# A change to a kernel

A Trainium2 kernel in raw Bass. Each change is traced through the code before it is run; then its result is given, and at the end why.

## The inputs

From the reference program:

~~~python
kernel_name = 'mk_seq_preln_d1_jaxref_r8_34f60e'
_drawn_inputs = setup_inputs
def setup_inputs(seed: int=0):
    np.random.seed(seed)
    _w = jnp.asarray
    def _L0_attn_setup():
        import jax, jax.numpy as jnp
        import numpy as np
        EPS = 1e-05
        NUM_HEADS = 16
        FEATURE_DIM = 16
        CHUNK = 64
        def _phi(x):
            f = x.shape[-1]
            return (x[..., :, None] * x[..., None, :]).reshape(*x.shape[:-1], f * f)
        key = jax.random.key(seed)
        ks = jax.random.split(key, 5)
        b, l, d = (4, 256, 128)
        h, f = (NUM_HEADS, FEATURE_DIM)
        hd = d // h
        scale = 0.02
        return {'hidden_states': jax.random.normal(ks[0], (b, l, d), jnp.float32), 'Wq': jax.random.normal(ks[1], (d, h * f), jnp.float32) * scale, 'Wk': jax.random.normal(ks[2], (d, h * f), jnp.float32) * scale, 'Wv': jax.random.normal(ks[3], (d, h * hd), jnp.float32) * scale, 'Wo': jax.random.normal(ks[4], (h * hd, d), jnp.float32) * scale}
    _L0_attn_in = _L0_attn_setup()
    def _L0_ffn_setup():
        import jax, jax.numpy as jnp
        import numpy as np
        B, S, D, E, K = (4, 256, 128, 8, 2)
        H = 4 * D
        key = jax.random.key(seed)
        ks = jax.random.split(key, 4)
        sc = lambda n: 1.0 / np.sqrt(n)
        return {'x': jax.random.normal(ks[0], (B, S, D), jnp.float32), 'gate_w': jax.random.normal(ks[1], (D, E), jnp.float32) * sc(D), 'gate_b': jnp.zeros((E,), jnp.float32), 'w1': jax.random.normal(ks[2], (E, D, H), jnp.float32) * sc(D), 'b1': jnp.zeros((E, H), jnp.float32), 'w2': jax.random.normal(ks[3], (E, H, D), jnp.float32) * sc(H), 'b2': jnp.zeros((E, D), jnp.float32)}
    _L0_ffn_in = _L0_ffn_setup()
    _d = {'L0_attn_hidden_states': _L0_attn_in['hidden_states'], 'L0_attn_Wq': _L0_attn_in['Wq'], 'L0_attn_Wk': _L0_attn_in['Wk'], 'L0_attn_Wv': _L0_attn_in['Wv'], 'L0_attn_Wo': _L0_attn_in['Wo'], 'L0_ffn_gate_w': _L0_ffn_in['gate_w'], 'L0_ffn_gate_b': _L0_ffn_in['gate_b'], 'L0_ffn_w1': _L0_ffn_in['w1'], 'L0_ffn_b1': _L0_ffn_in['b1'], 'L0_ffn_w2': _L0_ffn_in['w2'], 'L0_ffn_b2': _L0_ffn_in['b2']}
    _x0 = _d['L0_attn_hidden_states']
    _d['L0_attn_hidden_states'] = jax.random.normal(jax.random.fold_in(jax.random.key(seed), 1), (16, 256, 128), dtype=_x0.dtype)
    del _x0
    return _d
def setup_inputs(seed=0):
    import zlib
    import numpy as np
    out = dict(_drawn_inputs(seed))
    spreads = {'L0_ffn_gate_b': (0.0, 0.1), 'L0_ffn_b1': (0.0, 0.1), 'L0_ffn_b2': (0.0, 0.1)}
    factors = {}
    for name, (base, spread) in spreads.items():
        noise = np.random.default_rng([zlib.crc32(name.encode()), seed]).standard_normal(out[name].shape)
        drawn = base * np.exp(spread * noise) if base else spread * noise
        out[name] = jnp.asarray(drawn.astype(out[name].dtype))
    for name, factor in factors.items():
        out[name] = (out[name] * factor).astype(out[name].dtype)
    return out
~~~

## The kernel

This version passes the check below. Parts that the changes do not touch are left out, as marked.

~~~python
import numpy as np
import concourse.bass as bass
from concourse import mybir
from contextlib import ExitStack
class Turn:
    def __init__(self, n, lap, slot):
        self.n, self.lap, self.slot = n, lap, slot
def turn(offset, ring, total, lap=None):
    if lap is None:
        return Turn(offset, offset // ring, offset % ring) if 0 <= offset < total else None
    return Turn(lap * ring + offset, lap + offset // ring, offset % ring)
def after(engine, semaphore, count):
    if not (isinstance(count, int) and count <= 0):
        engine.wait_ge(semaphore, count)
def wait_apart(engine, semaphore, count, met):
    if not isinstance(count, int):
        count = engine.to_reg(count)
    engine.wait_ge(*met)
    engine.wait_ge(semaphore, count)
def attention_moe_kernel(nc, x, Wq, Wk, Wv, Wo, gate_w, gate_b, w1, b1, w2, b2, out):
    fp32 = mybir.dt.float32
    bf16 = mybir.dt.bfloat16
    i32 = mybir.dt.int32
    ALU = mybir.AluOpType
    ACT = mybir.ActivationFunctionType
    AX = mybir.AxisListType
    NB, L, D = x.shape
    P = 128
    NTK = L // P
    H, F, HD = 16, 16, 8
    E, _, FF = w1.shape
    FC = FF // P
    TOK = NB * L
    LN_EPS = 1e-5
    ATT_EPS = 1e-5
    TINY = 1e-30
    Q_SCALE = float(F) ** -0.5
    HG = P // F
    NG = H // HG
    PARTS = 3
    K_SLOTS = (0, 0, 0, 1, 1, 2)
    Q_SLOTS = (0, 1, 2, 0, 1, 0)
    SLOTS = len(K_SLOTS)
    KS = SLOTS * F
    GROUPS = 4
    GH = H // GROUPS
    STRIP = 32
    SUB = 16
    REGION = TOK + P
    ROWW = 2 * D + 4
    IDCOL = 2 * D
    NOWHERE = TOK
    TILES = TOK // P + E - 1
    RING = 4
    region = nc.dram_tensor("expert_rows", (E * REGION + P, ROWW), fp32, kind="Internal").ap()
    scratch = nc.dram_tensor("qk_parts", (2, 2, PARTS, H, F, L), bf16, kind="Internal").ap()
    ctx = ExitStack()
    with ctx:
        def sb(name, shape, dt=fp32):
            return ctx.enter_context(nc.sbuf_tensor(name, shape, dt))
        def sem(name):
            return ctx.enter_context(nc.semaphore(name))
# ... lines 63 to 73 left out
        before = sb("before", [P, P], bf16)
        ones = sb("ones", [P, P], bf16)
# ... lines 76 to 80 left out
        token = sb("token", [P, NTK])
        base = sb("base", [P, E])
# ... lines 83 to 103 left out
        row = [sb(f"row{i}", [P, NTK, ROWW]) for i in range(2)]
# ... lines 105 to 110 left out
        logit = sb("logit", [P, NTK, E])
        top = sb("top", [P, NTK])
        shifted = sb("shifted", [P, NTK, E])
        expo = sb("expo", [P, NTK, E])
        esum = sb("esum", [P, NTK])
        rsum = sb("rsum", [P, NTK])
        score = sb("score", [P, NTK, E])
        gap = sb("gap", [P, NTK, E, E])
        ahead = sb("ahead", [P, NTK, E, E])
        rank = sb("rank", [P, NTK, E])
        key0 = sb("key0", [P, NTK, E])
        key = sb("key", [P, NTK, E])
        chosen = sb("chosen", [P, NTK])
        onehot = sb("onehot", [P, NTK, E], bf16)
        picked = sb("picked", [P, NTK, E])
        weight = sb("weight", [P, NTK])
        place = sb("place", [P, NTK, E])
        placed = sb("placed", [P, NTK, E])
        nth = sb("nth", [P, NTK])
        slot_i = [sb(f"slot_i{i}", [P, NTK], i32) for i in range(2)]
        count = sb("count", [1, E])
        count_i = sb("count_i", [1, E], i32)
        ntile_f = sb("ntile_f", [1, E])
        ntile_i = sb("ntile_i", [1, E], i32)
        cum = [sb(f"cum{i}", [1, E]) for i in range(4)]
        passed = sb("passed", [1, TILES, E])
# ... lines 137 to 141 left out
        t_row = sb("t_row", [1, TILES])
        row_i = sb("row_i", [1, TILES], i32)
        expert_i = sb("expert_i", [1, TILES], i32)
        xr = [sb(f"xr{i}", [P, ROWW]) for i in range(RING)]
        xwT = [sb(f"xwT{i}", [P, P]) for i in range(2)]
        hb = [sb(f"hb{i}", [P, FF]) for i in range(2)]
        hT = [sb(f"hT{i}", [P, FF]) for i in range(2)]
        x2b = [sb(f"x2b{i}", [P, D]) for i in range(2)]
        token_of = [sb(f"token_of{i}", [P, 1], i32) for i in range(RING)]
        y_sb = [sb(f"y_sb{i}", [P, D]) for i in range(RING)]
        bank = [ctx.enter_context(nc.psum_tensor(f"bank{i}", [P, 512], fp32)) for i in range(8)]
        score_bank = bank[0:3]
        av_bank = bank[3:5]
        p5, p6, p7 = bank[5], bank[6], bank[7]
        up_bank = bank[0:2]
        xw_bank = bank[2]
        hT_bank = bank[3:5]
        down_bank = bank[5:7]
        attn_w = sem("attn_w")
        moe_w = sem("moe_w")
        pads_in = sem("pads_in")
        pool_const = sem("pool_const")
        pool_step = sem("pool_step")
        dve_const = sem("dve_const")
        x_ln_in = [sem(f"x_ln_in{i}") for i in range(2)]
        x_res_in = [sem(f"x_res_in{i}") for i in range(2)]
# ... lines 168 to 186 left out
        av_done = sem("av_done")
        u_ready = sem("u_ready")
        tu_done = sem("tu_done")
        den_step = sem("den_step")
# ... lines 191 to 193 left out
        wo_done = sem("wo_done")
        x2_ready = sem("x2_ready")
        ln2_step = sem("ln2_step")
        ln2_stats = sem("ln2_stats")
        ln2_var = sem("ln2_var")
        ln2_rstd = sem("ln2_rstd")
        x2n_ready = sem("x2n_ready")
        tx_done = sem("tx_done")
        x2nT_ready = sem("x2nT_ready")
        gate_done = sem("gate_done")
        logit_ready = sem("logit_ready")
        gap_ready = sem("gap_ready")
        shifted_ready = sem("shifted_ready")
        expo_ready = sem("expo_ready")
        route_step = sem("route_step")
        onehot_ready = sem("onehot_ready")
        prefix_done = sem("prefix_done")
        prefix_read = sem("prefix_read")
        row_ready = sem("row_ready")
        rows_out = [sem(f"rows_out{i}") for i in range(2)]
        table_step = sem("table_step")
        counts_ready = sem("counts_ready")
        table_ready = sem("table_ready")
        xr_in = [sem(f"xr_in{i}") for i in range(RING)]
        xwt_done = sem("xwt_done")
        xwT_ready = sem("xwT_ready")
        up_done = sem("up_done")
        hb_ready = sem("hb_ready")
        ht_done = sem("ht_done")
        hT_ready = sem("hT_ready")
        down_done = sem("down_done")
        x2b_ready = sem("x2b_ready")
        y_ready = sem("y_ready")
        y_out = [sem(f"y_out{i}") for i in range(RING)]
        ROUTE_STEPS = 15
        consts = (pool_const, 2)
        ATTN_WEIGHTS = 6 * 16
        MOE_WEIGHTS = 4 * 16
        PERIODS = NB + 5
        LOOP_FROM, LOOP_LAPS = 5, (NB - 7) // 2
        def periods(engine, period):
            def item_at(p, lap=None):
                return lambda lag, total=NB: turn(p - lag, 2, total, lap)
            for p in range(-1, LOOP_FROM):
                period(item_at(p))
            with engine.Fori(0, LOOP_LAPS) as lap:
                for p in range(LOOP_FROM, LOOP_FROM + 2):
                    period(item_at(p, lap))
            for p in range(LOOP_FROM + 2 * LOOP_LAPS, PERIODS):
                period(item_at(p))
        def upto(count):
            return min(count, NB) if isinstance(count, int) else count
        def steps(engine, step):
            def item_at(s, lap=None):
                return lambda lag: turn(s - lag, RING, TILES, lap)
# ... lines 249 to 258 left out
        def _(sp):
# ... lines 260 to 267 left out
            def load_x(b):
                after(sp, xn_ready, b.n - 1)
                sp.dma_start(x_ln[b.slot][:, :, :], x_tiles(b)).then_inc(x_ln_in[b.slot], 16)
            def load_residual(b):
                after(sp, x2_ready, b.n - 1)
                sp.dma_start(x_res[b.slot][:, :, :], x_tiles(b)).then_inc(x_res_in[b.slot], 16)
            def x_tiles(b):
                return x[bass.ds(b.n, 1)].rearrange("a (j p) d -> p (a j) d", p=P)
            def store_parts(b, o):
                wait_apart(sp, low_ready[o], b.n + 1, consts)
                if o == 0:
                    after(sp, stack_in[b.slot], 16 * 2 * SLOTS * b.lap)
                sp.dma_start(scratch[b.slot, o].rearrange("a (g h) f t -> (h f) a g t", g=NG),
                             parts[o][b.slot][:, :, :].rearrange("p a (g t) -> p a g t", g=NG)
                             ).then_inc(parts_out[b.slot], 16)
# ... lines 283 to 287 left out
            def period(at):
                if (b := at(1)):
                    load_stacks(b)
                if (b := at(-2)):
                    load_x(b)
                if (b := at(3)):
                    load_residual(b)
                if (b := at(0)):
                    store_parts(b, 0)
                    store_parts(b, 1)
# ... lines 298 to 300 left out
            for e in range(E):
                n = sp.value_load(count_i[0:1, e:e + 1], min_val=0, max_val=TOK)
                sp.dma_start(region[bass.ds(n + e * REGION, P), :], pad_rows[:, :]).then_inc(pads_in, 16)
            for i in range(2):
                sp.wait_ge(rows_out[i], 16 * NTK * (NB // 2))
            sp.wait_ge(pads_in, 16 * (E + 1))
            sp.wait_ge(table_ready, 1)
            def load_tile(t):
                after(sp, xwt_done, t.n - RING + 1)
                after(sp, x2b_ready, t.n - RING + 1)
                at_row = sp.value_load(row_i[0:1, bass.ds(t.n, 1)], min_val=0, max_val=E * REGION)
                sp.dma_start(xr[t.slot][:, :], region[bass.ds(at_row, P), :]).then_inc(xr_in[t.slot], 16)
# ... lines 313 to 322 left out
        def _(act):
            act.wait_ge(pool_const, 1)
            act.dma_start(region[E * REGION:E * REGION + P, :], pad_rows[:, :]).then_inc(pads_in, 16)
            def load_experts(p):
                if p == 1:
# ... lines 328 to 338 left out
            def square(b, g):
                for k in range(3):
                    act.wait_ge(scored, 12 * b.n + 3 * g + k + 1)
                    if k == 0:
                        after(act, av_done, GROUPS * (b.n - 1) + g + 1)
                    nc.scalar.activation(scores[g][:, k, :, :].rearrange("p h t -> p (h t)"),
                                         score_bank[k][:, :], ACT.Square, scale=Q_SCALE).then_inc(squared, 1)
            def exponent(b):
                act.wait_ge(shifted_ready, b.n + 1)
                after(act, onehot_ready, b.n)
                nc.scalar.activation(expo[:, :, :], shifted[:, :, :], ACT.Exp).then_inc(expo_ready, 1)
            def copy_xnT(b):
                act.wait_ge(tn_done, b.n + 1)
                after(act, v_done, b.n - 1)
                nc.scalar.copy(xnT[b.slot][:, :], p6[:, 0:L]).then_inc(xnT_ready, 1)
            def high(b, o):
                act.wait_ge(proj_done[o], b.n + 1)
                after(act, parts_out[b.slot], 32 * b.lap)
                nc.scalar.copy(parts[o][b.slot][:, 0, :], (p6, p5)[o][:, :]).then_inc(high_ready[o], 1)
            def middle(b, o):
                act.wait_ge(rest_ready[o], b.n + 1)
                nc.scalar.copy(parts[o][b.slot][:, 1, :], rest[o][:, :]).then_inc(mid_ready[o], 1)
            def copy_u(b, g):
                act.wait_ge(av_done, GROUPS * b.n + 2 * g + 2)
                after(act, tu_done, b.n)
                nc.scalar.copy(u_sb[g][:, :], av_bank[g][:, 0:L]).then_inc(u_ready, 1)
            def copy_oT(b):
                act.wait_ge(to_done, b.n + 1)
                after(act, wo_done, b.n)
                nc.scalar.copy(oT[:, :], p7[:, 0:L]).then_inc(oT_ready, 1)
            def copy_x2nT(b):
                act.wait_ge(tx_done, b.n + 1)
                after(act, gate_done, b.n)
                nc.scalar.copy(x2nT[:, :], p6[:, 0:L]).then_inc(x2nT_ready, 1)
            def period(at):
                new, core, late, tail, route, nxt = at(0), at(2), at(3), at(4), at(5), at(-1)
                if core:
                    square(core, 0)
                if new:
                    high(new, 0)
                if route:
                    exponent(route)
                if core:
                    square(core, 1)
                if new:
                    middle(new, 0)
                    high(new, 1)
                if late:
                    copy_u(late, 1)
                if core:
                    square(core, 2)
                if new:
                    middle(new, 1)
                if tail:
                    copy_x2nT(tail)
                if core:
                    square(core, 3)
                if nxt:
                    copy_xnT(nxt)
                if late:
                    copy_oT(late)
                if core:
                    copy_u(core, 0)
                if new and isinstance(new.n, int):
                    load_experts(new.n)
# ... lines 404 to 412 left out
            def copy_xwT(t):
                act.wait_ge(xwt_done, t.n + 1)
                after(act, up_done, t.n - 1)
                nc.scalar.copy(xwT[t.slot % 2][:, :], xw_bank[:, 0:P]).then_inc(xwT_ready, 1)
# ... lines 417 to 419 left out
        def _(pool):
            nc.gpsimd.memset(pad_rows[:, :], 0.0).then_inc(pool_step, 1)
            nc.gpsimd.memset(ident[:, :], 0.0)
            nc.gpsimd.memset(before[:, :], 1.0)
            nc.gpsimd.memset(ones[:, :], 1.0)
            nc.gpsimd.memset(minus_half[:, :], -0.5)
            nc.gpsimd.memset(ties[:, :, :], -TINY)
            nc.gpsimd.memset(base[:, :], -float(REGION)).then_inc(pool_step, 1)
            pool.wait_ge(pool_step, 2)
            nc.gpsimd.memset(pad_rows[:, IDCOL:IDCOL + 1].bitcast(i32), NOWHERE).then_inc(pool_const, 1)
            nc.gpsimd.affine_select(out=ident[:, :], in_=ident[:, :], compare_op=ALU.not_equal, fill=1.0,
                                    base=0, pattern=[[-1, P]], channel_multiplier=1)
# ... lines 432 to 436 left out
            nc.gpsimd.iota(tile_i[:, :], pattern=[[1, TILES]], base=0, channel_multiplier=0)
            nc.gpsimd.iota(token_i[:, :], pattern=[[P, NTK]], base=0, channel_multiplier=1).then_inc(pool_step, 1)
            pool.wait_ge(pool_step, 3)
            nc.gpsimd.tensor_copy(number1[:, :], number1_i[:, :])
            nc.gpsimd.tensor_copy(tile_no[:, :], tile_i[:, :])
            nc.gpsimd.tensor_copy(token[:, :], token_i[:, :]).then_inc(pool_const, 1)
            def mask(b, g):
                for k, of in ((0, 1), (2, 3)):
                    wait_apart(pool, squared, 12 * b.n + 3 * g + of, consts)
                    nc.gpsimd.affine_select(out=scores[g][:, k, :, :], in_=scores[g][:, k, :, :],
                                            compare_op=ALU.is_ge, fill=0.0, base=0,
                                            pattern=[[0, GH], [1, P]], channel_multiplier=-1).then_inc(masked, 1)
            def reciprocal_root(b, mv, ve, rstd, stats, var, done):
                wait_apart(pool, stats, b.n + 1, consts)
                nc.gpsimd.tensor_scalar_add(ve[:, :], mv[:, :, 1], LN_EPS).then_inc(var, 1)
                pool.wait_ge(var, b.n + 1)
                nc.gpsimd.tensor_tensor(rstd[:, :], ve[:, :], minus_half[:, :], ALU.pow).then_inc(done, 1)
            def compare(b):
                pool.wait_ge(logit_ready, b.n + 1)
                after(pool, onehot_ready, b.n)
                for j in range(NTK):
                    last = nc.gpsimd.tensor_tensor(gap[:, j, :, :], logit[:, j, :].unsqueeze(1).broadcast_to([P, E, E]),
                                                   logit[:, j, :].unsqueeze(2).broadcast_to([P, E, E]), ALU.subtract)
                last.then_inc(gap_ready, 1)
            def scatter(b):
                wait_apart(pool, row_ready, b.n + 1, consts)
                for j in range(NTK):
                    nc.gpsimd.indirect_dma_start(
                        out=region, out_offset=bass.IndirectOffsetOnAxis(ap=slot_i[b.slot][:, j:j + 1], axis=0),
                        in_=row[b.slot][:, j, :], in_offset=None).then_inc(rows_out[b.slot], 16)
            def norm1(b):
                reciprocal_root(b, mv1, ve1, rstd1, ln1_stats, ln1_var, ln1_rstd)
            def period(at):
                core, tail, route, nxt = at(2), at(4), at(5), at(-1)
                if core:
                    mask(core, 0)
                if route:
                    compare(route)
                if tail:
                    reciprocal_root(tail, mv2, ve2, rstd2, ln2_stats, ln2_var, ln2_rstd)
                if nxt:
                    norm1(nxt)
                if core:
                    mask(core, 1)
                    mask(core, 2)
                if route:
                    scatter(route)
                if core:
                    mask(core, 3)
# ... lines 486 to 488 left out
            def add_bias(t):
# ... lines 490 to 496 left out
                nc.gpsimd.tensor_copy(token_of[t.slot][:, :],
                                      xr[t.slot][:, IDCOL:IDCOL + 1].bitcast(i32)).then_inc(x2b_ready, 1)
            def scatter_out(t):
                wait_apart(pool, y_ready, t.n + 1, consts)
                nc.gpsimd.indirect_dma_start(
                    out=out.rearrange("b l d -> (b l) d"),
                    out_offset=bass.IndirectOffsetOnAxis(ap=token_of[t.slot][:, 0:1], axis=0),
                    in_=y_sb[t.slot][:, :], in_offset=None,
                    bounds_check=TOK - 1, oob_is_err=False).then_inc(y_out[t.slot], 16)
            def step(at):
                if (t := at(0)):
                    add_bias(t)
                if (t := at(2)):
                    scatter_out(t)
            steps(pool, step)
        @block.vector
        def _(dve):
            for i in range(2):
                nc.vector.memset(v_ext[i][:, :, :, :, :], 0.0)
                nc.vector.memset(row[i][:, :, :], 0.0).then_inc(dve_const, 1)
            dve.wait_ge(dve_const, 2)
            for i in range(2):
# ... lines 519 to 529 left out
            def norm1_stats(b):
                dve.wait_ge(x_ln_in[b.slot], 16 * (b.lap + 1))
                norm_stats(b, x_ln[b.slot], stats1, mv1, ln1_step, ln1_stats)
            def norm1_apply(b):
                dve.wait_ge(ln1_rstd, b.n + 1)
                after(dve, tn_done, b.n)
                for j in range(NTK):
                    ins = nc.vector.tensor_scalar(xn[:, j, :], x_ln[b.slot][:, j, :], mv1[:, j, 0:1],
                                                  rstd1[:, j:j + 1], ALU.subtract, ALU.mult)
                ins.then_inc(xn_ready, 1)
            def split(b, o):
                dve.wait_ge(high_ready[o], b.n + 1)
                nc.vector.tensor_tensor(rest[o][:, :], (p6, p5)[o][:, :], parts[o][b.slot][:, 0, :],
                                        ALU.subtract).then_inc(rest_ready[o], 1)
            def low(b, o):
                dve.wait_ge(mid_ready[o], b.n + 1)
                nc.vector.tensor_tensor(parts[o][b.slot][:, 2, :], rest[o][:, :], parts[o][b.slot][:, 1, :],
                                        ALU.subtract).then_inc(low_ready[o], 1)
            def place_v(b):
                dve.wait_ge(v_done, b.n + 1)
                after(dve, av_done, GROUPS * (b.n - 1))
                for r in range(2):
                    ins = nc.vector.tensor_copy(
                        v_ext[b.slot][:, :, r, :, SUB * r:SUB * r + HD],
                        p5[:, 0:NTK * H * HD].rearrange("p (j x r d) -> p j x r d", j=NTK, r=2, d=HD)[:, :, :, r, :])
                ins.then_inc(v_ready, 1)
            def divide(b):
                dve.wait_ge(tu_done, b.n + 1)
                heads = p5[:, :].rearrange("p (j h w) -> p j h w", h=HG, w=SUB)
                nc.vector.tensor_scalar_add(den[:, :, :], heads[:, :, :, HD], ATT_EPS).then_inc(den_step, 1)
                dve.wait_ge(den_step, 2 * b.n + 1)
                nc.vector.reciprocal(rden[:, :, :], den[:, :, :]).then_inc(den_step, 1)
                dve.wait_ge(den_step, 2 * b.n + 2)
                after(dve, to_done, b.n)
                nc.vector.tensor_tensor(o_sb[:, :, :, :].rearrange("p j g (h d) -> p (j g) h d", d=HD),
                                        heads[:, :, :, 0:HD],
                                        rden[:, :, :].unsqueeze(3).broadcast_to([P, NG * NTK, HG, HD]),
                                        ALU.mult).then_inc(o_ready, 1)
            def residual(b):
                dve.wait_ge(wo_done, b.n + 1)
                dve.wait_ge(x_res_in[b.slot], 16 * (b.lap + 1))
                after(dve, rows_out[b.slot], 16 * NTK * b.lap)
                nc.vector.tensor_tensor(row[b.slot][:, :, D:2 * D],
                                        p7[:, 0:NTK * D].rearrange("p (j d) -> p j d", j=NTK),
                                        x_res[b.slot][:, :, :], ALU.add).then_inc(x2_ready, 1)
                dve.wait_ge(x2_ready, b.n + 1)
                norm_stats(b, row[b.slot][:, :, D:2 * D], stats2, mv2, ln2_step, ln2_stats)
            def norm2_apply(b):
                dve.wait_ge(ln2_rstd, b.n + 1)
                after(dve, tx_done, b.n - 1)
                for j in range(NTK):
                    ins = nc.vector.tensor_scalar(x2n[b.slot][:, j, :], row[b.slot][:, j, D:2 * D],
                                                  mv2[:, j, 0:1], rstd2[:, j:j + 1], ALU.subtract, ALU.mult)
                ins.then_inc(x2n_ready, 1)
            def wide(ap):
                return ap.unsqueeze(2).broadcast_to([P, NTK, E])
            def shared(ap):
                return ap.unsqueeze(1).broadcast_to([P, NTK, E])
            def route_logits(b):
                dve.wait_ge(gate_done, b.n + 1)
                nc.vector.tensor_tensor(logit[:, :, :], p7[:, 0:NTK * E].rearrange("p (j e) -> p j e", j=NTK),
                                        shared(gb_sb[:, :]), ALU.add).then_inc(logit_ready, 1)
                dve.wait_ge(logit_ready, b.n + 1)
                nc.vector.reduce_max(top[:, :], logit[:, :, :], AX.X).then_inc(route_step, 1)
                dve.wait_ge(route_step, ROUTE_STEPS * b.n + 1)
                nc.vector.tensor_tensor(shifted[:, :, :], logit[:, :, :], wide(top[:, :]),
                                        ALU.subtract).then_inc(shifted_ready, 1)
            def stepped(b, k, ins):
                ins.then_inc(route_step, 1)
                dve.wait_ge(route_step, ROUTE_STEPS * b.n + k)
            def route_choice(b):
                dve.wait_ge(expo_ready, b.n + 1)
                stepped(b, 2, nc.vector.reduce_sum(esum[:, :], expo[:, :, :], AX.X))
                stepped(b, 3, nc.vector.reciprocal(rsum[:, :], esum[:, :]))
                stepped(b, 4, nc.vector.tensor_tensor(score[:, :, :], expo[:, :, :], wide(rsum[:, :]), ALU.mult))
                stepped(b, 5, nc.vector.scalar_tensor_tensor(out=key0[:, :, :], in0=score[:, :, :], scalar=0.0,
                                                          in1=shared(number1[:, :]), op0=ALU.is_gt, op1=ALU.mult))
                dve.wait_ge(gap_ready, b.n + 1)
                stepped(b, 6, nc.vector.tensor_tensor(ahead[:, :, :, :], gap[:, :, :, :],
                                                   ties[:, :, :].unsqueeze(1).broadcast_to([P, NTK, E, E]),
                                                   ALU.is_ge))
                stepped(b, 7, nc.vector.reduce_sum(rank[:, :, :], ahead[:, :, :, :], AX.X))
                stepped(b, 8, nc.vector.scalar_tensor_tensor(out=key[:, :, :], in0=rank[:, :, :], scalar=1.5,
                                                          in1=key0[:, :, :], op0=ALU.is_lt, op1=ALU.mult))
                stepped(b, 9, nc.vector.reduce_max(chosen[:, :], key[:, :, :], AX.X))
                after(dve, prefix_done, b.n)
                nc.vector.tensor_tensor(onehot[:, :, :], key[:, :, :], wide(chosen[:, :]),
                                        ALU.is_equal).then_inc(onehot_ready, 1)
            def route_row(b):
                dve.wait_ge(onehot_ready, b.n + 1)
                stepped(b, 10, nc.vector.tensor_tensor(picked[:, :, :], onehot[:, :, :], score[:, :, :], ALU.mult))
                stepped(b, 11, nc.vector.reduce_sum(weight[:, :], picked[:, :, :], AX.X))
                for j in range(NTK):
                    nc.vector.tensor_scalar(row[b.slot][:, j, 0:D], x2n[b.slot][:, j, :], weight[:, j:j + 1], None,
                                            ALU.mult)
                nc.vector.tensor_copy(row[b.slot][:, :, IDCOL].bitcast(i32), token[:, :])
                stepped(b, 12, nc.vector.tensor_scalar_add(token[:, :], token[:, :], float(L)))
            def route_place(b):
                dve.wait_ge(prefix_done, b.n + 1)
                nc.vector.tensor_tensor(place[:, :, :], p7[:, 0:NTK * E].rearrange("p (j e) -> p j e", j=NTK),
                                        shared(base[:, :]), ALU.add).then_inc(route_step, 1)
                dve.wait_ge(route_step, ROUTE_STEPS * b.n + 13)
                nc.vector.tensor_tensor(base[:, :], base[:, :], p7[:, NTK * E:(NTK + 1) * E],
                                        ALU.add).then_inc(prefix_read, 1)
                nc.vector.tensor_tensor(placed[:, :, :], onehot[:, :, :], place[:, :, :],
                                        ALU.mult).then_inc(route_step, 1)
                dve.wait_ge(route_step, ROUTE_STEPS * b.n + 14)
                nc.vector.reduce_sum(nth[:, :], placed[:, :, :], AX.X).then_inc(route_step, 1)
                dve.wait_ge(route_step, ROUTE_STEPS * b.n + 15)
                nc.vector.scalar_tensor_tensor(out=slot_i[b.slot][:, :], in0=chosen[:, :], scalar=float(REGION),
                                               in1=nth[:, :], op0=ALU.mult, op1=ALU.add).then_inc(row_ready, 1)
            def period(at):
                new, vb, late, tail, route, nxt = at(0), at(1), at(3), at(4), at(5), at(-1)
                if route:
                    route_logits(route)
                if new:
                    split(new, 0)
                if tail:
                    residual(tail)
                if nxt:
                    norm1_stats(nxt)
                if new:
                    low(new, 0)
                    split(new, 1)
                if tail:
                    norm2_apply(tail)
                if nxt:
                    norm1_apply(nxt)
                if new:
                    low(new, 1)
                if route:
                    route_choice(route)
                if late:
                    divide(late)
                if route:
                    route_row(route)
                    route_place(route)
                if vb:
                    place_v(vb)
            periods(dve, period)
            ts = [0]
            def tabled(ins):
                ts[0] += 1
                ins.then_inc(table_step, 1)
                dve.wait_ge(table_step, ts[0])
            dve.wait_ge(prefix_read, NB)
            tabled(nc.vector.tensor_scalar_add(count[:, :], base[0:1, :], float(REGION)))
            nc.vector.tensor_copy(count_i[:, :], count[:, :]).then_inc(counts_ready, 1)
            tabled(nc.vector.tensor_scalar(ntile_f[:, :], count[:, :], 1.0 / P,
                                            (P - 1) / P - 0.5 + 0.5 / P, ALU.mult, ALU.add))
            tabled(nc.vector.tensor_copy(ntile_i[:, :], ntile_f[:, :]))
            tabled(nc.vector.tensor_copy(cum[0][:, :], ntile_i[:, :]))
            for k in range(3):
                d = 1 << k
                nc.vector.tensor_copy(cum[k + 1][:, 0:d], cum[k][:, 0:d])
                tabled(nc.vector.tensor_tensor(cum[k + 1][:, d:E], cum[k][:, d:E], cum[k][:, 0:E - d], ALU.add))
            per_tile = cum[3][:, :].unsqueeze(1).broadcast_to([1, TILES, E])
            tabled(nc.vector.tensor_tensor(passed[:, :, :],
                                            tile_no[:, :].unsqueeze(2).broadcast_to([1, TILES, E]),
                                            per_tile, ALU.is_ge))
            nc.vector.reduce_sum(tile_e[:, :], passed[:, :, :], AX.X)
            tabled(nc.vector.tensor_tensor(passed_c[:, :, :], passed[:, :, :], per_tile, ALU.mult))
            tabled(nc.vector.reduce_max(first[:, :], passed_c[:, :, :], AX.X))
            nc.vector.tensor_tensor(local[:, :], tile_no[:, :], first[:, :], ALU.subtract)
            tabled(nc.vector.tensor_scalar(e_row[:, :], tile_e[:, :], float(REGION), None, ALU.mult))
            tabled(nc.vector.scalar_tensor_tensor(out=t_row[:, :], in0=local[:, :], scalar=float(P),
                                                   in1=e_row[:, :], op0=ALU.mult, op1=ALU.add))
            nc.vector.tensor_scalar(row_i[:, :], t_row[:, :], float(E * REGION), None, ALU.min)
            nc.vector.tensor_scalar(expert_i[:, :], tile_e[:, :], float(E - 1), None,
                                    ALU.min).then_inc(table_ready, 1)
            dve.wait_ge(table_ready, 1)
            dve.wait_ge(moe_w, MOE_WEIGHTS)
            def step(at):
                if (t := at(0)):
# ... lines 704 to 706 left out
                    nc.vector.tensor_tensor(hb[t.slot % 2][:, :], up_bank[t.slot % 2][:, :],
                                            b1_sb[:, bass.ds(e * FF, FF)], ALU.add).then_inc(hb_ready, 1)
                if (t := at(2)):
                    dve.wait_ge(down_done, t.n + 1)
                    dve.wait_ge(x2b_ready, t.n + 1)
                    after(dve, y_out[t.slot], 16 * t.lap)
                    nc.vector.tensor_tensor(y_sb[t.slot][:, :], down_bank[t.slot % 2][:, 0:D],
                                            x2b[t.slot % 2][:, :], ALU.add).then_inc(y_ready, 1)
            steps(dve, step)
        @block.tensor
        def _(pe):
            def mm(o, l, r, start=True, stop=True):
                return nc.tensor.matmul(o, lhsT=l, rhs=r, start=start, stop=stop)
            def transpose(o, i):
                return nc.tensor.transpose(o, i, ident[:, :])
            def score(b, g):
                if g == 0:
                    pe.wait_ge(stack_in[b.slot], 16 * 2 * SLOTS * (b.lap + 1))
                qs, ks = stack[0][b.slot], stack[1][b.slot]
                for k, (kt, qt) in enumerate(((0, 0), (0, 1), (1, 1))):
                    after(pe, squared, 12 * b.n + 3 * (g - 1) + k + 1)
                    for c in range(GH):
                        h = HG * (g // 2) + 2 * c + g % 2
                        last = mm(score_bank[k][:, c * P:(c + 1) * P], ks[:, h, kt * P:(kt + 1) * P],
                                  qs[:, h, qt * P:(qt + 1) * P])
                    last.then_inc(scored, 1)
            def weigh(b, g):
                gg, r = g // 2, g % 2
                pe.wait_ge(masked, 8 * b.n + 2 * g + 2)
                if g == 0:
                    pe.wait_ge(v_ready, b.n + 1)
                if r == 0:
                    after(pe, u_ready, 2 * (b.n - 1) + gg + 1)
                v = v_ext[b.slot]
                for c in range(GH):
                    mm(av_bank[gg][STRIP * c:STRIP * (c + 1), 0:L], v[:, 0, r, GH * gg + c, :],
                       scores[g][:, 0:2, c, :], start=r == 0, stop=False)
                for c in range(GH):
                    last = mm(av_bank[gg][STRIP * c:STRIP * (c + 1), P:L], v[:, 1, r, GH * gg + c, :],
                              scores[g][:, 2, c, :], start=False, stop=r == 1)
                last.then_inc(av_done, 1)
            def transpose_u(b):
                pe.wait_ge(u_ready, 2 * b.n + 2)
                after(pe, rest_ready[1], upto(b.n + 4))
                after(pe, v_ready, upto(b.n + 2))
                for g in range(NG):
                    for j in range(NTK):
                        c = j * NG + g
                        last = transpose(p5[:, c * P:(c + 1) * P], u_sb[g][:, j * P:(j + 1) * P])
                last.then_inc(tu_done, 1)
            def transpose_xn(b):
                pe.wait_ge(xn_ready, b.n + 1)
                after(pe, x2nT_ready, b.n - 4)
                after(pe, rest_ready[0], b.n)
                for j in range(NTK):
                    last = transpose(p6[:, j * P:(j + 1) * P], xn[:, j, :])
                last.then_inc(tn_done, 1)
            def project(b, o):
                pe.wait_ge(xnT_ready, b.n + 1)
                if o == 1:
                    after(pe, v_ready, b.n - 1)
                for g in range(NG):
                    last = mm((p6, p5)[o][:, g * L:(g + 1) * L], (wq_sb, wk_sb)[o][:, g * P:(g + 1) * P],
                              xnT[b.slot][:, :])
                last.then_inc(proj_done[o], 1)
            def project_v(b):
                after(pe, o_ready, b.n - 1)
                after(pe, rest_ready[1], upto(b.n + 2))
                for j in range(NTK):
                    last = mm(p5[:, j * P:(j + 1) * P], xnT[b.slot][:, j * P:(j + 1) * P], wv_sb[:, :])
                last.then_inc(v_done, 1)
            def transpose_o(b):
                pe.wait_ge(o_ready, b.n + 1)
                after(pe, logit_ready, b.n)
                for j in range(NTK):
                    last = transpose(p7[:, j * P:(j + 1) * P], o_sb[:, j, :, :].rearrange("p g n -> p (g n)"))
                last.then_inc(to_done, 1)
            def project_o(b):
                pe.wait_ge(oT_ready, b.n + 1)
                for j in range(NTK):
                    last = mm(p7[:, j * P:(j + 1) * P], oT[:, j * P:(j + 1) * P], wo_sb[:, :])
                last.then_inc(wo_done, 1)
            def transpose_x2n(b):
                pe.wait_ge(x2n_ready, b.n + 1)
                after(pe, rest_ready[0], upto(b.n + 5))
                for j in range(NTK):
                    last = transpose(p6[:, j * P:(j + 1) * P], x2n[b.slot][:, j, :])
                last.then_inc(tx_done, 1)
            def gate(b):
                pe.wait_ge(x2nT_ready, b.n + 1)
                after(pe, prefix_read, b.n)
                for j in range(NTK):
                    last = mm(p7[:, j * E:(j + 1) * E], x2nT[:, j * P:(j + 1) * P], gw_sb[:, :])
                last.then_inc(gate_done, 1)
            def prefix(b):
                pe.wait_ge(onehot_ready, b.n + 1)
                after(pe, x2_ready, upto(b.n + 2))
                mm(p7[:, 0:E], before[:, :], onehot[:, 0, :])
                mm(p7[:, E:2 * E], before[:, :], onehot[:, 1, :], stop=False)
                mm(p7[:, E:2 * E], ones[:, :], onehot[:, 0, :], start=False)
                mm(p7[:, 2 * E:3 * E], ones[:, :], onehot[:, 0, :], stop=False)
                mm(p7[:, 2 * E:3 * E], ones[:, :], onehot[:, 1, :], start=False).then_inc(prefix_done, 1)
            pe.wait_ge(pool_const, 2)
            pe.wait_ge(attn_w, ATTN_WEIGHTS)
            def period(at):
                new, vb, core, late, tail, route, nxt = at(0), at(1), at(2), at(3), at(4), at(5), at(-1)
                if core:
                    score(core, 0)
                if late:
                    weigh(late, 2)
                if tail:
                    project_o(tail)
                if new:
                    project(new, 0)
                if core:
                    score(core, 1)
                if late:
                    weigh(late, 3)
                if new:
                    project(new, 1)
                if core:
                    score(core, 2)
                    weigh(core, 0)
                if late:
                    transpose_u(late)
                if tail:
                    transpose_x2n(tail)
                if core:
                    score(core, 3)
                if route:
                    prefix(route)
                if core:
                    weigh(core, 1)
                if tail:
                    gate(tail)
                if vb:
                    project_v(vb)
                if nxt:
                    transpose_xn(nxt)
                if late:
                    transpose_o(late)
            periods(pe, period)
            pe.wait_ge(moe_w, MOE_WEIGHTS)
            pe.wait_ge(table_ready, 1)
            def transpose_xw(t):
                pe.wait_ge(xr_in[t.slot], 16 * (t.lap + 1))
                after(pe, xwT_ready, t.n)
                transpose(xw_bank[:, 0:P], xr[t.slot][:, 0:D]).then_inc(xwt_done, 1)
            def go_up(t):
                e = pe.value_load(expert_i[0:1, bass.ds(t.n, 1)], min_val=0, max_val=E - 1)
                pe.wait_ge(xwT_ready, t.n + 1)
                after(pe, hb_ready, t.n - 1)
                mm(up_bank[t.slot % 2][:, :], xwT[t.slot % 2][:, :],
                   w1_sb[:, bass.ds(e * FF, FF)]).then_inc(up_done, 1)
            def transpose_h(t):
                pe.wait_ge(hb_ready, t.n + 1)
                after(pe, hT_ready, t.n - 1)
                for c in range(FC):
                    last = transpose(hT_bank[t.slot % 2][:, c * P:(c + 1) * P], hb[t.slot % 2][:, c * P:(c + 1) * P])
                last.then_inc(ht_done, 1)
            def go_down(t):
# ... lines 868 to 870 left out
                for c in range(FC):
                    last = mm(down_bank[t.slot % 2][:, 0:D], hT[t.slot % 2][:, c * P:(c + 1) * P],
                              w2_sb[:, bass.ds(e * (FC * D) + c * D, D)], start=c == 0, stop=c == FC - 1)
                last.then_inc(down_done, 1)
# ... lines 875 to 885 left out
_INS = ['L0_attn_hidden_states', 'L0_attn_Wq', 'L0_attn_Wk', 'L0_attn_Wv', 'L0_attn_Wo', 'L0_ffn_gate_w',
        'L0_ffn_gate_b', 'L0_ffn_w1', 'L0_ffn_b1', 'L0_ffn_w2', 'L0_ffn_b2']
def kernel(**inputs):
# ... lines 889 to 894 left out
    for name in _INS:
        a = _np.ascontiguousarray(inputs[name])
        arrays[f"in_{name}"] = a
        args.append(nc.dram_tensor(f"in_{name}", a.shape, _mybir.dt.from_np(a.dtype), kind="ExternalInput").ap())
    shape = inputs[_INS[0]].shape
    args.append(nc.dram_tensor("out_0", shape, _mybir.dt.float32, kind="ExternalOutput").ap())
# ... lines 901 to 904 left out
~~~

## The check

Each version is built for the chip and then run in the instruction-level simulator with its race detector on. The run must end, and the outputs must be finite and agree with the reference within bounds. A version can fail by a data race, a semaphore race, a deadlock, NaN or inf, wrong values, a read of memory that it has not written, or a refusal by the build. The simulator fills memory that was never written with NaN and refuses most reads of bytes that still belong to an earlier tile.

## Change 1, to the kernel above

~~~diff
--- before.py
+++ after.py
@@ -152,6 +152,7 @@
         bank = [ctx.enter_context(nc.psum_tensor(f"bank{i}", [P, 512], fp32)) for i in range(8)]
         score_bank = bank[0:3]
         av_bank = bank[3:5]
+        prefix_bank = av_bank[1]
         p5, p6, p7 = bank[5], bank[6], bank[7]
         up_bank = bank[0:2]
         xw_bank = bank[2]
@@ -203,6 +204,7 @@
         gate_done = sem("gate_done")
         logit_ready = sem("logit_ready")
         gap_ready = sem("gap_ready")
+        top_ready = sem("top_ready")
         shifted_ready = sem("shifted_ready")
         expo_ready = sem("expo_ready")
         route_step = sem("route_step")
@@ -225,7 +227,7 @@
         x2b_ready = sem("x2b_ready")
         y_ready = sem("y_ready")
         y_out = [sem(f"y_out{i}") for i in range(RING)]
-        ROUTE_STEPS = 15
+        ROUTE_STEPS = 12
         consts = (pool_const, 2)
         ATTN_WEIGHTS = 6 * 16
         MOE_WEIGHTS = 4 * 16
@@ -380,11 +382,11 @@
                     exponent(route)
                 if core:
                     square(core, 1)
+                if late:
+                    copy_u(late, 1)
                 if new:
                     middle(new, 0)
                     high(new, 1)
-                if late:
-                    copy_u(late, 1)
                 if core:
                     square(core, 2)
                 if new:
@@ -590,8 +592,8 @@
                 nc.vector.tensor_tensor(logit[:, :, :], p7[:, 0:NTK * E].rearrange("p (j e) -> p j e", j=NTK),
                                         shared(gb_sb[:, :]), ALU.add).then_inc(logit_ready, 1)
                 dve.wait_ge(logit_ready, b.n + 1)
-                nc.vector.reduce_max(top[:, :], logit[:, :, :], AX.X).then_inc(route_step, 1)
-                dve.wait_ge(route_step, ROUTE_STEPS * b.n + 1)
+                nc.vector.reduce_max(top[:, :], logit[:, :, :], AX.X).then_inc(top_ready, 1)
+                dve.wait_ge(top_ready, b.n + 1)
                 nc.vector.tensor_tensor(shifted[:, :, :], logit[:, :, :], wide(top[:, :]),
                                         ALU.subtract).then_inc(shifted_ready, 1)
             def stepped(b, k, ins):
@@ -599,55 +601,51 @@
                 dve.wait_ge(route_step, ROUTE_STEPS * b.n + k)
             def route_choice(b):
                 dve.wait_ge(expo_ready, b.n + 1)
-                stepped(b, 2, nc.vector.reduce_sum(esum[:, :], expo[:, :, :], AX.X))
-                stepped(b, 3, nc.vector.reciprocal(rsum[:, :], esum[:, :]))
-                stepped(b, 4, nc.vector.tensor_tensor(score[:, :, :], expo[:, :, :], wide(rsum[:, :]), ALU.mult))
-                stepped(b, 5, nc.vector.scalar_tensor_tensor(out=key0[:, :, :], in0=score[:, :, :], scalar=0.0,
+                stepped(b, 1, nc.vector.reduce_sum(esum[:, :], expo[:, :, :], AX.X))
+                stepped(b, 2, nc.vector.reciprocal(rsum[:, :], esum[:, :]))
+                stepped(b, 3, nc.vector.tensor_tensor(score[:, :, :], expo[:, :, :], wide(rsum[:, :]), ALU.mult))
+                stepped(b, 4, nc.vector.scalar_tensor_tensor(out=key0[:, :, :], in0=score[:, :, :], scalar=0.0,
                                                           in1=shared(number1[:, :]), op0=ALU.is_gt, op1=ALU.mult))
                 dve.wait_ge(gap_ready, b.n + 1)
-                stepped(b, 6, nc.vector.tensor_tensor(ahead[:, :, :, :], gap[:, :, :, :],
+                stepped(b, 5, nc.vector.tensor_tensor(ahead[:, :, :, :], gap[:, :, :, :],
                                                    ties[:, :, :].unsqueeze(1).broadcast_to([P, NTK, E, E]),
                                                    ALU.is_ge))
-                stepped(b, 7, nc.vector.reduce_sum(rank[:, :, :], ahead[:, :, :, :], AX.X))
-                stepped(b, 8, nc.vector.scalar_tensor_tensor(out=key[:, :, :], in0=rank[:, :, :], scalar=1.5,
+                stepped(b, 6, nc.vector.reduce_sum(rank[:, :, :], ahead[:, :, :, :], AX.X))
+                stepped(b, 7, nc.vector.scalar_tensor_tensor(out=key[:, :, :], in0=rank[:, :, :], scalar=1.5,
                                                           in1=key0[:, :, :], op0=ALU.is_lt, op1=ALU.mult))
-                stepped(b, 9, nc.vector.reduce_max(chosen[:, :], key[:, :, :], AX.X))
+                stepped(b, 8, nc.vector.reduce_max(chosen[:, :], key[:, :, :], AX.X))
                 after(dve, prefix_done, b.n)
                 nc.vector.tensor_tensor(onehot[:, :, :], key[:, :, :], wide(chosen[:, :]),
                                         ALU.is_equal).then_inc(onehot_ready, 1)
+            def route_place(b):
+                dve.wait_ge(prefix_done, b.n + 1)
+                nc.vector.tensor_tensor(place[:, :, :], prefix_bank[:, 0:NTK * E].rearrange("p (j e) -> p j e", j=NTK),
+                                        shared(base[:, :]), ALU.add).then_inc(route_step, 1)
+                dve.wait_ge(route_step, ROUTE_STEPS * b.n + 9)
+                nc.vector.tensor_tensor(base[:, :], base[:, :], prefix_bank[:, NTK * E:(NTK + 1) * E],
+                                        ALU.add).then_inc(prefix_read, 1)
+                nc.vector.tensor_tensor(picked[:, :, :], onehot[:, :, :], score[:, :, :], ALU.mult)
+                stepped(b, 10, nc.vector.tensor_tensor(placed[:, :, :], onehot[:, :, :], place[:, :, :], ALU.mult))
+                nc.vector.reduce_sum(weight[:, :], picked[:, :, :], AX.X)
+                stepped(b, 11, nc.vector.reduce_sum(nth[:, :], placed[:, :, :], AX.X))
+                nc.vector.scalar_tensor_tensor(out=slot_i[b.slot][:, :], in0=chosen[:, :], scalar=float(REGION),
+                                               in1=nth[:, :], op0=ALU.mult, op1=ALU.add)
             def route_row(b):
-                dve.wait_ge(onehot_ready, b.n + 1)
-                stepped(b, 10, nc.vector.tensor_tensor(picked[:, :, :], onehot[:, :, :], score[:, :, :], ALU.mult))
-                stepped(b, 11, nc.vector.reduce_sum(weight[:, :], picked[:, :, :], AX.X))
                 for j in range(NTK):
                     nc.vector.tensor_scalar(row[b.slot][:, j, 0:D], x2n[b.slot][:, j, :], weight[:, j:j + 1], None,
                                             ALU.mult)
-                nc.vector.tensor_copy(row[b.slot][:, :, IDCOL].bitcast(i32), token[:, :])
+                nc.vector.tensor_copy(row[b.slot][:, :, IDCOL].bitcast(i32), token[:, :]).then_inc(row_ready, 1)
                 stepped(b, 12, nc.vector.tensor_scalar_add(token[:, :], token[:, :], float(L)))
-            def route_place(b):
-                dve.wait_ge(prefix_done, b.n + 1)
-                nc.vector.tensor_tensor(place[:, :, :], p7[:, 0:NTK * E].rearrange("p (j e) -> p j e", j=NTK),
-                                        shared(base[:, :]), ALU.add).then_inc(route_step, 1)
-                dve.wait_ge(route_step, ROUTE_STEPS * b.n + 13)
-                nc.vector.tensor_tensor(base[:, :], base[:, :], p7[:, NTK * E:(NTK + 1) * E],
-                                        ALU.add).then_inc(prefix_read, 1)
-                nc.vector.tensor_tensor(placed[:, :, :], onehot[:, :, :], place[:, :, :],
-                                        ALU.mult).then_inc(route_step, 1)
-                dve.wait_ge(route_step, ROUTE_STEPS * b.n + 14)
-                nc.vector.reduce_sum(nth[:, :], placed[:, :, :], AX.X).then_inc(route_step, 1)
-                dve.wait_ge(route_step, ROUTE_STEPS * b.n + 15)
-                nc.vector.scalar_tensor_tensor(out=slot_i[b.slot][:, :], in0=chosen[:, :], scalar=float(REGION),
-                                               in1=nth[:, :], op0=ALU.mult, op1=ALU.add).then_inc(row_ready, 1)
             def period(at):
                 new, vb, late, tail, route, nxt = at(0), at(1), at(3), at(4), at(5), at(-1)
-                if route:
-                    route_logits(route)
+                if tail:
+                    residual(tail)
                 if new:
                     split(new, 0)
-                if tail:
-                    residual(tail)
                 if nxt:
                     norm1_stats(nxt)
+                if route:
+                    route_choice(route)
                 if new:
                     low(new, 0)
                     split(new, 1)
@@ -657,15 +655,16 @@
                     norm1_apply(nxt)
                 if new:
                     low(new, 1)
-                if route:
-                    route_choice(route)
                 if late:
                     divide(late)
                 if route:
-                    route_row(route)
                     route_place(route)
+                if tail:
+                    route_logits(tail)
                 if vb:
                     place_v(vb)
+                if route:
+                    route_row(route)
             periods(dve, period)
             ts = [0]
             def tabled(ins):
@@ -737,6 +736,8 @@
                     pe.wait_ge(v_ready, b.n + 1)
                 if r == 0:
                     after(pe, u_ready, 2 * (b.n - 1) + gg + 1)
+                    if gg == 1:
+                        after(pe, prefix_read, b.n - 2)
                 v = v_ext[b.slot]
                 for c in range(GH):
                     mm(av_bank[gg][STRIP * c:STRIP * (c + 1), 0:L], v[:, 0, r, GH * gg + c, :],
@@ -794,18 +795,17 @@
                 last.then_inc(tx_done, 1)
             def gate(b):
                 pe.wait_ge(x2nT_ready, b.n + 1)
-                after(pe, prefix_read, b.n)
                 for j in range(NTK):
                     last = mm(p7[:, j * E:(j + 1) * E], x2nT[:, j * P:(j + 1) * P], gw_sb[:, :])
                 last.then_inc(gate_done, 1)
             def prefix(b):
                 pe.wait_ge(onehot_ready, b.n + 1)
-                after(pe, x2_ready, upto(b.n + 2))
-                mm(p7[:, 0:E], before[:, :], onehot[:, 0, :])
-                mm(p7[:, E:2 * E], before[:, :], onehot[:, 1, :], stop=False)
-                mm(p7[:, E:2 * E], ones[:, :], onehot[:, 0, :], start=False)
-                mm(p7[:, 2 * E:3 * E], ones[:, :], onehot[:, 0, :], stop=False)
-                mm(p7[:, 2 * E:3 * E], ones[:, :], onehot[:, 1, :], start=False).then_inc(prefix_done, 1)
+                after(pe, u_ready, upto(b.n + 3) * 2)
+                mm(prefix_bank[:, 0:E], before[:, :], onehot[:, 0, :])
+                mm(prefix_bank[:, E:2 * E], before[:, :], onehot[:, 1, :], stop=False)
+                mm(prefix_bank[:, E:2 * E], ones[:, :], onehot[:, 0, :], start=False)
+                mm(prefix_bank[:, 2 * E:3 * E], ones[:, :], onehot[:, 0, :], stop=False)
+                mm(prefix_bank[:, 2 * E:3 * E], ones[:, :], onehot[:, 1, :], start=False).then_inc(prefix_done, 1)
             pe.wait_ge(pool_const, 2)
             pe.wait_ge(attn_w, ATTN_WEIGHTS)
             def period(at):
@@ -829,13 +829,12 @@
                     weigh(core, 0)
                 if late:
                     transpose_u(late)
+                if route:
+                    prefix(route)
                 if tail:
                     transpose_x2n(tail)
                 if core:
                     score(core, 3)
-                if route:
-                    prefix(route)
-                if core:
                     weigh(core, 1)
                 if tail:
                     gate(tail)
~~~

### Trace

1. Diff in order.
 - New name `prefix_bank = av_bank[1]`, which is bank 4.
 - New semaphore `top_ready`; `ROUTE_STEPS` goes from 15 to 12.
 - ACT period: `copy_u(late, 1)` moves ahead of `middle(new, 0)`.
 - `route_logits`: its step 1 moves to `top_ready`.
 - `route_choice`: steps renumbered 1 to 8.
 - `route_place`: reads bank 4, takes over `picked` and `weight`, loses the `row_ready` increment. `route_row`: now last, and increments `row_ready` on the IDCOL copy.
 - DVE period: reordered, with `route_logits(tail)` one period earlier.
 - PE: `weigh` with gg 1 gains a `prefix_read` wait. `gate` loses its `prefix_read` wait. `prefix` swaps its `x2_ready` wait for `u_ready`, writes bank 4, and runs after `transpose_u`.

2. Items in period p: nxt=p+1, new=p, vb=p-1, core=p-2, late=p-3, tail=p-4, route=p-5. Straight periods are -1 to 4, the loop gives 5 to 12 (four laps), and then 13 to 20 follow.

3. Does `prefix` overwrite attention sums in bank 4? `weigh(late,2)` and `weigh(late,3)` fill it, and `copy_u(late,1)` drains it. `prefix(b)` waits for `upto(b.n + 3) * 2`. At p=5, b=0 and late=2, so the count is 6. `copy_u(2,1)` is increment 2·2+2=6, and `copy_u(3,0)` comes later in ACT's order. At p=12, b=7: count 20, late=9, 2·9+2=20. At p=20, b=15: min(18,16)·2=32, the total of u increments. The drain is therefore finished before the write.

4. Does the next `weigh` overwrite prefix sums still being read? `weigh(b,2)` runs at p=b+3. The previous period's prefix was item b-3, whose `prefix_read` makes the count b-2, exactly the new wait. At p=6: b=3, count 1, and item 0 was read in period 5. In the loop the first value is lap·2, which is 0 on lap 0; existing waits such as `after(act, onehot_ready, b.n)` have that form too. The increment sits on the base addition, and the `place` read before it was waited at step 9. Both DVE reads are covered.

5. One prefix after another at the end: at p=20 `prefix(15)` follows `prefix(14)` with no `weigh` between. It waits for `onehot_ready` 16, and DVE issues that onehot after both reads of item 14; VectorE's queue is strict FIFO by the Trainium skill. DVE's own waits at steps 10 to 12 of item 14 also stand between. Bank 4 has no third engine on it there.

6. Accumulation bits. The Trainium skill says a first matmul clears the bits over the whole bank in the quadrants written. `prefix` writes all 128 partitions, and each start falls after the previous column group has finished (0:8, then 8:16 with its pair, then 16:24 with its pair). The later `weigh(b,2)` starts each 32-partition strip with `start=r == 0`, clearing what prefix left. Between `weigh` r=0 and r=1 on bank 4, can prefix intervene? In PE order groups 2 and 3 both precede `transpose_u` and `prefix`, so the open group is not cut.

7. Waits lost on bank 7. `gate(tail)` now lacks `prefix_read`, but no prefix touches p7 now. Its remaining predecessor is `residual`'s read of p7: `gate` waits for `x2nT_ready`, behind `tx_done`, `x2n_ready`, `ln2_rstd` and the stats that follow `x2_ready`. `transpose_o(late)` waits `logit_ready` >= late, which is p-3, so the logits of item p-4=tail have been read; `route_logits(tail)` supplies it in the same period. `project_o` waits for `oT_ready`. The dropped `x2_ready` wait in `prefix` protected only p7.

8. Step counts. Choice gives 1 to 8, `place` 9, `placed` 10, `nth` 11, token 12. All three functions for one item run within one period, with no other item's step between. Item 0 ends at 12, and item 1 first waits for 13. `top_ready` has one increment per item and a wait of b+1.

9. DVE reads after writes. `picked` has no increment; `placed` follows and is waited at step 10 before `weight` reads `picked`. `weight` precedes `nth`, waited at step 11, and `route_row` reads `weight` later. In-order DVE makes a later completion cover the earlier one. `slot_i` precedes the IDCOL copy that carries `row_ready`, and so do both row writes. Its old reader, the scatter of b-2, was waited out by `residual(b)` on `rows_out[b.slot]` one period before.

10. Shared routing buffers with logits early. `route_logits(tail)` overwrites `logit` and `shifted` of route. Pool's `compare(route)` finished before `gap_ready`, and ACT's `exponent(route)` before `expo_ready`; `route_choice(route)` waited for both earlier in that DVE period. `score`, `chosen` and `weight` are not touched by it. `route_row(route)` reads `x2n[route.slot]`, while `norm2_apply(tail)` wrote the opposite slot. The next writer of that slot comes a period later on DVE.

11. Is there a cycle? `route_choice(route)` now sits before `low(new,0)`. It needs ACT `exponent` (after `square(core,0)` and `high(new,0)`) and Pool `compare` (after `mask(core,0)`). Those need only `score(core,0)` and `project(new,0)` from PE. `shifted` comes from the previous period. `copy_u(late,1)` needs `weigh(late,3)`, which precedes `project(new,1)` and uses masks from the previous period; so `high(new,1)` is not starved. `transpose_u` needs `split(new,1)`; `prefix` needs onehot, made before that. `route_place` waits for `prefix_done`, and `route_logits` for `gate_done`, behind `score(core,3)`, `mask(core,1)` and `copy_x2nT`, none of which wait for later DVE work.

12. Late scatter: Pool's `scatter(route)` waits for DVE's final block, which first needs `place_v(vb)`, `project_v`, `gate` and `weigh(core,1)`. Those use masks 0 and 1, issued before scatter; only `mask(core,3)` is behind it, and `weigh(late,3)` needs that a period later. `residual` at the head of period p waits for rows of item p-6, scattered at p-1. PE's path to `project_o(tail)` passes `score(core,0)`, which waits for no mask, and `weigh(late,2)`, whose mask preceded scatter. At p=4, tail=0 exists without route, and at p=20 route=15 without tail; the guards cover both.

13. Expert phase: bank 4 becomes part of `hT_bank`. PE waits for `table_ready`, after DVE's `prefix_read` NB. The pad writes still overlap only the last scatter, in disjoint region rows; the wait lines there are left out. `load_stacks`, `norm_stats`, `step` and `steps` are partly unseen, though the change leaves them alone.

14. Weighing: no fault was found. The riskiest access is the prefix group in bank 4 between attention groups, closed by `after(pe, u_ready, upto(b.n + 3) * 2)` ahead and `after(pe, prefix_read, b.n - 2)` behind. The forecast is a pass; the remaining doubt is an overlooked ordering in the reshuffled queues.

Verdict before the run: it passes the check (chance of passing: 88 in 100).

### Result

The version passed the check.

## Why change 1 passed

A near version deadlocked:

~~~text
DeadlockException: Deadlock detected!
simulate(): machine quiescent with 38 timeline(s) still parked — deadlock:
  Core 0: DVE waits for an instruction of its own.
  The program has branches, so an instruction said to be still to come may never run.
  Core 0: DVE is stuck at I-2610 (TensorTensor, kernel.py:596): route_step (Sem157) is 13 and must be >= 14. DVE I-25
~~~

From that version to this one:

~~~diff
--- before.py
+++ after.py
@@ -205,4 +205,5 @@
         logit_ready = sem("logit_ready")
         gap_ready = sem("gap_ready")
+        top_ready = sem("top_ready")
         shifted_ready = sem("shifted_ready")
         expo_ready = sem("expo_ready")
@@ -227,5 +228,5 @@
         y_ready = sem("y_ready")
         y_out = [sem(f"y_out{i}") for i in range(RING)]
-        ROUTE_STEPS = 13
+        ROUTE_STEPS = 12
         consts = (pool_const, 2)
         ATTN_WEIGHTS = 6 * 16
@@ -592,6 +593,6 @@
                                         shared(gb_sb[:, :]), ALU.add).then_inc(logit_ready, 1)
                 dve.wait_ge(logit_ready, b.n + 1)
-                nc.vector.reduce_max(top[:, :], logit[:, :, :], AX.X).then_inc(route_step, 1)
-                dve.wait_ge(route_step, ROUTE_STEPS * b.n + 1)
+                nc.vector.reduce_max(top[:, :], logit[:, :, :], AX.X).then_inc(top_ready, 1)
+                dve.wait_ge(top_ready, b.n + 1)
                 nc.vector.tensor_tensor(shifted[:, :, :], logit[:, :, :], wide(top[:, :]),
                                         ALU.subtract).then_inc(shifted_ready, 1)
@@ -601,17 +602,17 @@
             def route_choice(b):
                 dve.wait_ge(expo_ready, b.n + 1)
-                stepped(b, 2, nc.vector.reduce_sum(esum[:, :], expo[:, :, :], AX.X))
-                stepped(b, 3, nc.vector.reciprocal(rsum[:, :], esum[:, :]))
-                stepped(b, 4, nc.vector.tensor_tensor(score[:, :, :], expo[:, :, :], wide(rsum[:, :]), ALU.mult))
-                stepped(b, 5, nc.vector.scalar_tensor_tensor(out=key0[:, :, :], in0=score[:, :, :], scalar=0.0,
+                stepped(b, 1, nc.vector.reduce_sum(esum[:, :], expo[:, :, :], AX.X))
+                stepped(b, 2, nc.vector.reciprocal(rsum[:, :], esum[:, :]))
+                stepped(b, 3, nc.vector.tensor_tensor(score[:, :, :], expo[:, :, :], wide(rsum[:, :]), ALU.mult))
+                stepped(b, 4, nc.vector.scalar_tensor_tensor(out=key0[:, :, :], in0=score[:, :, :], scalar=0.0,
                                                           in1=shared(number1[:, :]), op0=ALU.is_gt, op1=ALU.mult))
                 dve.wait_ge(gap_ready, b.n + 1)
-                stepped(b, 6, nc.vector.tensor_tensor(ahead[:, :, :, :], gap[:, :, :, :],
+                stepped(b, 5, nc.vector.tensor_tensor(ahead[:, :, :, :], gap[:, :, :, :],
                                                    ties[:, :, :].unsqueeze(1).broadcast_to([P, NTK, E, E]),
                                                    ALU.is_ge))
-                stepped(b, 7, nc.vector.reduce_sum(rank[:, :, :], ahead[:, :, :, :], AX.X))
-                stepped(b, 8, nc.vector.scalar_tensor_tensor(out=key[:, :, :], in0=rank[:, :, :], scalar=1.5,
+                stepped(b, 6, nc.vector.reduce_sum(rank[:, :, :], ahead[:, :, :, :], AX.X))
+                stepped(b, 7, nc.vector.scalar_tensor_tensor(out=key[:, :, :], in0=rank[:, :, :], scalar=1.5,
                                                           in1=key0[:, :, :], op0=ALU.is_lt, op1=ALU.mult))
-                stepped(b, 9, nc.vector.reduce_max(chosen[:, :], key[:, :, :], AX.X))
+                stepped(b, 8, nc.vector.reduce_max(chosen[:, :], key[:, :, :], AX.X))
                 after(dve, prefix_done, b.n)
                 nc.vector.tensor_tensor(onehot[:, :, :], key[:, :, :], wide(chosen[:, :]),
@@ -621,11 +622,11 @@
                 nc.vector.tensor_tensor(place[:, :, :], prefix_bank[:, 0:NTK * E].rearrange("p (j e) -> p j e", j=NTK),
                                         shared(base[:, :]), ALU.add).then_inc(route_step, 1)
-                dve.wait_ge(route_step, ROUTE_STEPS * b.n + 10)
+                dve.wait_ge(route_step, ROUTE_STEPS * b.n + 9)
                 nc.vector.tensor_tensor(base[:, :], base[:, :], prefix_bank[:, NTK * E:(NTK + 1) * E],
                                         ALU.add).then_inc(prefix_read, 1)
                 nc.vector.tensor_tensor(picked[:, :, :], onehot[:, :, :], score[:, :, :], ALU.mult)
-                stepped(b, 11, nc.vector.tensor_tensor(placed[:, :, :], onehot[:, :, :], place[:, :, :], ALU.mult))
+                stepped(b, 10, nc.vector.tensor_tensor(placed[:, :, :], onehot[:, :, :], place[:, :, :], ALU.mult))
                 nc.vector.reduce_sum(weight[:, :], picked[:, :, :], AX.X)
-                stepped(b, 12, nc.vector.reduce_sum(nth[:, :], placed[:, :, :], AX.X))
+                stepped(b, 11, nc.vector.reduce_sum(nth[:, :], placed[:, :, :], AX.X))
                 nc.vector.scalar_tensor_tensor(out=slot_i[b.slot][:, :], in0=chosen[:, :], scalar=float(REGION),
                                                in1=nth[:, :], op0=ALU.mult, op1=ALU.add)
@@ -635,5 +636,5 @@
                                             ALU.mult)
                 nc.vector.tensor_copy(row[b.slot][:, :, IDCOL].bitcast(i32), token[:, :]).then_inc(row_ready, 1)
-                stepped(b, 13, nc.vector.tensor_scalar_add(token[:, :], token[:, :], float(L)))
+                stepped(b, 12, nc.vector.tensor_scalar_add(token[:, :], token[:, :], float(L)))
             def period(at):
                 new, vb, late, tail, route, nxt = at(0), at(1), at(3), at(4), at(5), at(-1)
~~~

The weak place is the DVE period, where `route_logits(tail)` now sits between `route_place(route)` and `route_row(route)`. A semaphore that one engine both increments and waits for at `steps * item + k` works only if no other item's step falls between an item's steps.

In the near version `route_logits` still incremented `route_step` and waited for `ROUTE_STEPS * b.n + 1` with 13 steps. In period 4, item 0's `reduce_max` makes the count 1. In period 5, item 0's choice brings it to 9 and its place to 12. Item 1's `reduce_max` then makes 13, while item 1 waits for 13·1+1 = 14. The missing increment is item 0's `stepped(b, 13, ...)`, in `route_row`, behind that wait on the same engine. The message shows these numbers: `route_step` is 13 and must be >= 14, at a TensorTensor (`shifted`), and DVE waits for an instruction of its own.

Here `reduce_max` increments `top_ready` and DVE waits for `b.n + 1` on it, so `route_step` carries only steps 1 to 12 of one item, finished within one period; item 1 first waits for 13. In the kernel before the change, `route_logits`, `route_choice`, `route_row` and `route_place` all took the same item in one period, which protected the shared counter.

The rule comes from the code and the message: an engine executing its waits in order cannot pass one whose increment it issues later.

On a chip. No chip run of this version is shown, and a pass in the simulator leaves that open.

The trace in hindsight. The forecast was right. Step 8 decided it: `route_step` holds 1 to 12 for one item "with no other item's step between", and `top_ready` has one increment per item, which is what the near version lacked. Steps 3 to 6 close the move of prefix to bank 4: the recounted waits are 6 at p=5, 20 at p=12 and 32 at p=20, and `b.n - 2` gives 1 at p=6. Recounted, one detail is unsupported: step 13 says that the pad writes overlap only the last scatter. The last printed wait on `rows_out` before the pads is `residual(15)`'s, for seven turns of slot 1, which reaches item 13; unless a line left out waits longer, the scatter of item 14 can overlap the pads as well. Its rows are also disjoint from the pad rows, so the conclusion stands. Steps 11 and 12 order the queues correctly; the pass settles, for the simulator, the doubt about an overlooked ordering. Step 13 leaves the unseen pad waits and helpers open from the print.

To carry over. When one routine of a software-pipelined chain moves to an earlier period, replay every semaphore that counts `steps * item + k` in the new issue order; if another item's step now falls between two of an item's steps, those counts no longer fit, and giving that step its own semaphore, as `top_ready` here, is one cure.
